# A change to a kernel

A Trainium2 kernel in raw Bass. Each change is traced through the code before it is run; then its result is given, and at the end why.

## The inputs

From the reference program:

~~~python
kernel_name = 'mk_gnn_resnorm_d2_gnn_r8_173e5e'
~~~

The reference program's inputs, by name, type and shape:

~~~text
x: float32 [6250, 128]
src: int32 [200000]
dst: int32 [200000]
L0_gnn_W1: float32 [128, 128]
L0_gnn_b1: float32 [128]
L0_gnn_W2: float32 [256, 128]
L0_gnn_b2: float32 [128]
L0_gnn_W3: float32 [128, 128]
L0_gnn_b3: float32 [128]
L1_gnn_W1: float32 [128, 128]
L1_gnn_att_src1: float32 [128]
L1_gnn_att_dst1: float32 [128]
L1_gnn_b1: float32 [128]
L1_gnn_W2: float32 [128, 128]
L1_gnn_att_src2: float32 [128]
L1_gnn_att_dst2: float32 [128]
L1_gnn_b2: float32 [128]
~~~

## The kernel

This version passes the check below. Parts that the changes do not touch are left out, as marked.

~~~python
from contextlib import ExitStack
import concourse.bass as bass
from concourse import mybir
from concourse.alu_op_type import AluOpType as ALU
F32 = mybir.dt.float32
I32 = mybir.dt.int32
BF16, I16 = mybir.dt.bfloat16, mybir.dt.int16
ACT = mybir.ActivationFunctionType
AX_X = mybir.AxisListType.X
P = 128
BIG = 1.0e30
SLOPE = 0.2
EPS = 1e-5
class Tally:
    def __init__(self, sem):
        self.sem, self.n = sem, 0
    def up(self, n=1):
        self.n += n
        return self.sem
def cut(total, size, small):
    at, groups = 0, []
    while at < total:
        step = size if total - at >= size + small else min(small, total - at)
        groups.append((at, at + step))
        at += step
    return groups
def short(k0, k1):
    cuts = [k0] + [k for k in range(k0 + 3, k1 - 1, 2)] + [k1]
    return list(zip(cuts, cuts[1:]))
def totals(slots, amounts):
    so_far, out = {}, []
    for slot, amount in zip(slots, amounts):
        so_far[slot] = so_far.get(slot, 0) + amount
        out.append(so_far[slot])
    return out
def edge_network(nc, t, out):
    N, F = t["x"].shape
    L = t["src"].shape[1]
    NB = -(-N // P)
    NP = NB * P
    FULL, REST = N // P, N % P
    G, RING, RINGB, RINGO, AHEAD = 8, 3, 4, 3, 2
    G1, RING1, PIECE = 8, 3, 7
    PIECES = -(-NB // PIECE)
    W = F + 2
    batches = [(k, min(k + 7, NB)) for k in range(0, NB, 7)]
    B = len(batches)
# ... lines 48 to 52 left out
    CB = -(-L // P)
    BL = CB * P
    WINDOWS = NP + P
    P_compact = nc.dram_tensor("P_compact", (WINDOWS, F), F32).ap()
    rank_rows = nc.dram_tensor("rank_rows", (2, P * BL), BF16).ap()
    first_ranks = nc.dram_tensor("first_ranks", (1, P * CB), I32).ap()
    Q_table = nc.dram_tensor("Q_table", (NP, F), F32).ap()
    H_table = nc.dram_tensor("H_table", (NP, W), F32).ap()
    run_max = nc.dram_tensor("run_max", (P * L, F), F32).ap()
    run_sum = nc.dram_tensor("run_sum", (P * L, W), F32).ap()
    bounds_table = nc.dram_tensor("bounds_table", (NP, 2), F32).ap()
    ad_edges = nc.dram_tensor("ad_edges", (P * L, 1), F32).ap()
    with ExitStack() as ctx:
        def sb(name, shape, dt=F32):
            return ctx.enter_context(nc.sbuf_tensor(name, shape, dt))
        def sem(name):
            return ctx.enter_context(nc.semaphore(name))
        def nodes(flat, width):
            return flat[:, 0:NB * width].rearrange("p (k f) -> p k f", f=width)
# ... lines 72 to 75 left out
        code_bias = sb("code_bias", [P, PIECES])
        code, block_at = sb("code", [P, PIECES, P], I16), sb("block_at", [P, PIECE, P], BF16)
        ident_b = sb("ident_b", [P, P], BF16)
        block_at_i = sb("block_at_i", [P, PIECE], I32)
        src_row = sb("src_row", [P, 3, P], I32)
        one_src, one_rows = sb("one_src", [1, P], I32), sb("one_rows", [P, W])
# ... lines 82 to 95 left out
        before = sb("before", [P, 1], I32)
        first_rank, first_rank_i = sb("first_rank", [P, CB]), sb("first_rank_i", [P, CB], I32)
        total, iota_col = sb("total", [P, 2]), sb("iota_col", [P, 1])
        first_row = pair[0:1, :, :].rearrange("p s l -> p (s l)").bitcast(I32)
        onto, scanned, m1T = (work[:, NP + a * 512:NP + b * 512].rearrange("p (s e) -> p s e", e=512)
                              for a, b in ((0, 3), (3, 5), (5, 7)))
        weights = {n: sb(n, [P, w]) for n, w in (
# ... lines 103 to 116 left out
        zero_wide = sb("zero_wide", [P, L // 3])
        zero_tile = zero_wide[:, 0:W]
        assert L % 3 == 0
        r = {n: sb("r_" + n, [P, P]) for n in ("dfirst", "dlast", "link", "rs", "ma", "ms", "l", "cc")}
        state, state_shift = sb("state", [P, P]), sb("state_shift", [P, 3, P])
        fix, fix_s, fix_i = sb("fix", [P, W]), sb("fix_s", [P, 5]), sb("fix_i", [P, 1], I32)
        first_start_i, first_bounds = sb("first_start_i", [P, 1], I32), sb("first_bounds", [P, 2])
        bounds_sb, fix_f = sb("bounds_sb", [P, NB, 2]), sb("fix_f", [P, 3])
        two = sb("two", [P, 2, NB])
        stats, moments = sb("stats", [P, NB, 6]), sb("moments", [P, NB, 2])
        dcol = sb("dcol", [P, 2])
        gz, gl = sb("gz", [P, 2, 2, G1 + 1]), sb("gl", [P, 2, G1 + 1])
        gl_pairs = gl[:, :, :].rearrange("p r c -> p (r c)")[:, 1:1 + 2 * G1].rearrange("p (r c) -> p r c", c=G1)
        gw = sb("gw", [P, 2, 2, G1])
        ad_first = sb("ad_first", [P, 1])
        ps = [ctx.enter_context(nc.psum_tensor(f"ps{i}", [P, 512], F32)) for i in range(8)]
        blocks_ps = ps[2][:, :].bitcast(BF16)[:, 0:PIECE * P].rearrange("p (k e) -> p k e", e=P)
        dst_rows = ring_a[:, :].bitcast(I32)[:, 0:NP].rearrange("p (k e) -> p k e", e=P)
        below = ring_a[:, 0:NP].rearrange("p (k e) -> p k e", e=P)
        p_stage, q_stage = nodes(tab_flat, F), nodes(ring_b, F)
        q_ring = ring_a[:, 0:RING * G * F].rearrange("p (s g f) -> p s g f", s=RING, f=F)
        w_ring = turned[:, 0:RING * G * F].rearrange("p (s g f) -> p s g f", s=RING, f=F)
        b_ring = ring_b[:, :].bitcast(BF16)[:, 0:RINGB * 2 * G * P].rearrange("p (s r e) -> p s r e", s=RINGB, r=2)
        o_ring = tab_flat[:, 0:RINGO * G * F].rearrange("p (s g f) -> p s g f", s=RINGO, f=F)
        beside = {n: x[:, :].bitcast(BF16)[:, 2 * a:] for n, x, a in (
            ("q", ring_a, RING * G * F), ("w", turned, RING * G * F), ("b", ring_b, RINGB * G * P),
            ("dst", dst_i, 8), ("ad", ad_wide, 0))}
        q_split = [beside[n][:, a * 3 * PIECE * F:(a + 1) * 3 * PIECE * F].rearrange("p (k s f) -> p k s f", s=3, f=F)
                   for n, a in (("b", 0), ("ad", 0), ("dst", 0), ("w", 1), ("w", 0), ("q", 1), ("q", 0))]
        q_hot = [beside[n][:, a:a + PIECE * P].rearrange("p (k e) -> p k e", e=P)
                 for n, a in (("q", 6 * PIECE * F), ("w", 6 * PIECE * F), ("b", 3 * PIECE * F), ("b", 4 * PIECE * F))]
        q_rests = [work[:, NP + a * 512:NP + a * 512 + PIECE * F].rearrange("p (k f) -> p k f", f=F) for a in (3, 5)]
        q_blocks_ps = ps[6][:, :].bitcast(BF16)[:, 0:PIECE * P].rearrange("p (k e) -> p k e", e=P)
        assert NB == PIECE * PIECES
        E0, E1 = nodes(ring_a, F), nodes(ring_a, W)
        turned1 = ring_b[:, 0:NP]
        rest_space = pair[:, :, :].rearrange("p s l -> p (s l)").bitcast(F32)
        h_ring = ring_a[:, 0:RING1 * G1 * W].rearrange("p (s g f) -> p s g f", s=RING1, f=W)
        r_ring = ring_b[:, 0:RING1 * G1 * W].rearrange("p (s g f) -> p s g f", s=RING1, f=W)
        hot_space = [x[:, RING1 * G1 * W:NB * W].bitcast(BF16)[:, 0:4 * PIECE * P].rearrange("p (c k e) -> p c k e", c=4, e=P)
                     for x in (ring_a, ring_b)]
        flat = t["dst"].rearrange("p l -> (p l)")
        flat_dst = flat.rearrange("(c e) -> c e", e=P)
        flat_src = t["src"].rearrange("p l -> (p l)").rearrange("(c e) -> c e", e=P)
        quads = [(g, a, min(4, j1 - j0 - a)) for g, (j0, j1) in enumerate(groups) for a in range(0, j1 - j0, 4)]
        NQ = len(quads)
        last_of = {g: i for i, (g, a, n) in enumerate(quads)}
        ROUND = RING * 2
        ROUNDS = sum(n == 4 and j1 - j0 == G for (g, a, n) in quads for j0, j1 in [groups[g]]) // ROUND
        assert RING == 3 and all(groups[g] == (g * G, g * G + G) for g in range(RING * ROUNDS))
        q_picks = {RING * r + RING - 1: r - 2 for r in range(2, ROUNDS)}
        NQPICK = len(q_picks)
        pieces_after = {1: (0, 1), 2: (2,), 3: (3, 4), 4: (5,), 5: (6,)}
        by_product = [g for g, (j0, j1) in enumerate(groups1) if j1 - j0 == G1 and g >= 2]
        picks = {g: i for i, g in enumerate(by_product)}
        NPICK = len(by_product)
        TURN, SHARE = 12, 12
        TURNS = (NPICK - RING1) // TURN
        by_row = [TURN * (i + 1) + RING1 for i in range(TURNS)]
        assert SHARE * (TURN - 1) >= P and all(g in picks for g in by_row) and TURN % RING1 == 0
        q_value = totals([g % RING for g in range(NG)], [16 * (j1 - j0 - (g in q_picks)) for g, (j0, j1) in enumerate(groups)])
        w_value = totals([g % RING for g in range(NG)], [16 * (j1 - j0) for j0, j1 in groups])
        b_value = totals([g % RINGB for g in range(NG)], [16] * NG)
        o_value = totals([g % RINGO for g in range(NG)], [16] * NG)
        by_dma = [(j0, j1 - (g in picks) - (g in by_row)) for g, (j0, j1) in enumerate(groups1)]
        h_value = totals([g % RING1 for g in range(NG1)] * 2, [16 * (j1 - j0) for j0, j1 in by_dma] * 2)
        r_value = totals([g % RING1 for g in range(NG1)] * 2, [16] * (2 * NG1))
        row_slot = [i % 2 for i in range(NQPICK)] + [i % 3 for i in range(NPICK)] * 2
        row_value = totals(row_slot, [16] * (NQPICK + 2 * NPICK))
        def node_value(b, use):
            k0, k1 = batches[b]
            return 16 * (k1 - k0) * use
# ... lines 189 to 200 left out
        w_landed = [sem(f"w_slot{i}") for i in range(RING)]
        b_landed = [sem(f"b_slot{i}") for i in range(RINGB)]
        h_landed = [sem(f"h_slot{i}") for i in range(RING1)]
        row_landed = [sem(f"src_row{i}") for i in range(3)]
# ... lines 205 to 221 left out
        dcol_made, dcol_spread, bounds_made, edge_consts = (
            sem(n) for n in ("dcol_made", "dcol_spread", "bounds_made", "edge_consts"))
        att_turned, att_t_copied, att_made, att_copied = (
            sem(n) for n in ("att_turned", "att_t_copied", "att_made", "att_copied"))
        q_high, q_rest, q_mid, q_low = (sem(n) for n in ("q_high", "q_rest", "q_mid", "q_low"))
        onto_made, placed, relued, multiplied, scan_done, turned_back, evacuated = (
            sem(n) for n in ("onto_made", "placed", "relued", "multiplied", "scan_done", "turned_back", "evacuated"))
        ones_made, spread_made, rooted, centred, normed, normed_late = (
            sem(n) for n in ("ones_made", "spread_made", "rooted", "centred", "normed", "normed_late"))
        bias_ended, proj_turned, proj_copied, proj_made, proj_att, proj_tab = (
            sem(n) for n in ("bias_ended", "proj_turned", "proj_copied", "proj_made", "proj_att", "proj_tab"))
        split_high, split_rest, split_mid, split_low = (
            sem(n) for n in ("split_high", "split_rest", "split_mid", "split_low"))
        coded, hot_made, picked, row_added, blocks_put = (
            sem(n) for n in ("coded", "hot_made", "picked", "row_added", "blocks_put"))
        scores_made, scores_exped, scaled, summed, tops_put = (
# ... lines 238 to 243 left out
        def sync_program(sync):
# ... lines 245 to 273 left out
            def load_windows(g, column, free):
                j0, j1 = groups[g]
                slot = g % RING
                if g >= RING:
                    sync.wait_ge(placed, free)
                for a in range(0, j1 - j0, 4):
                    n = min(4, j1 - j0 - a)
                    _, at = nc.values_load_multi_w_load_instructions(
                        first_row[0:1, bass.ds(column + a, n)], engines=[sync.engine], min_val=0, max_val=WINDOWS - P,
                        skip_runtime_bounds_check_because="ranks are below the number of nodes")
                    for i in range(n):
                        sync.dma_start(w_ring[:, slot, a + i, :], P_compact[bass.ds(at[i], P), :]).then_inc(w_landed[slot], 16)
# ... lines 286 to 296 left out
            def store_tables(pc):
                k0, k1 = batches[pc % B]
                sync.wait_ge(proj_tab, 3 * pc + 3)
                if pc == 0:
                    sync.wait_ge(ones_made, 1)
                sync.dma_start(H_table.rearrange("(k p) f -> p k f", p=P)[:, k0:k1, :], tab[:, k0:k1, :]).then_inc(h_stored, 16)
# ... lines 303 to 306 left out
            for layer in range(2):
                def load_src_row(column, slot, free):
                    sync.wait_ge(coded, free)
                    sync.dma_start(src_row[:, slot, :], t["srcL"][bass.ds(column, 1), :].to_broadcast([P, P])).then_inc(row_landed[slot], 16)
                def list_rows(column):
                    sync.dma_start(one_src[:, :], t["srcL"][bass.ds(column, 1), :]).then_inc(one_ready, 16)
                def fetch_rows(e0):
                    n = min(SHARE, P - e0)
                    _, row = nc.values_load_multi_w_load_instructions(
                        one_src[0:1, e0:e0 + n], engines=[sync.engine], min_val=0, max_val=NP - 1,
                        skip_runtime_bounds_check_because="sources are numbers of nodes")
                    for d in range(n):
                        sync.dma_start(one_rows[e0 + d:e0 + d + 1, :], H_table[bass.ds(row[d], 1), :]).then_inc(one_landed[layer], 16)
                def move_rows(g, landed):
                    sync.wait_ge(one_landed[layer], landed)
                    sync.dma_start(h_ring[:, g % RING1, G1 - 2, :], one_rows[:, :]).then_inc(one_ready, 16)
                def store_sums(g, column, n, sums, tops):
                    sync.wait_ge(summed, sums)
                    sync.wait_ge(tops_put, tops)
                    sync.dma_start(run_sum.rearrange("(p l) f -> p l f", p=P)[:, bass.ds(column, n), :],
                                   r_ring[:, g % RING1, 0:n, :]).then_inc(r_stored[g % RING1], 16)
                at0, step0 = NQPICK + layer * NPICK, layer * NG1
                ready0 = 16 + layer * 32 * TURNS
                def free_value(g):
                    return max(at0 + picks[g] - 2, at0)
                def plain_step(g):
                    j0, j1 = groups1[g]
                    if g + 4 in picks:
                        load_src_row(groups1[g + 4][1] - 1, picks[g + 4] % 3, free_value(g + 4))
                    store_sums(g, j0, j1 - j0, layer * L + j1, step0 + g + 1)
# ... lines 337 to 349 left out
                    def counted(by, value):
                        return (turn * RING1 + by) * (TURN // RING1) + (value - by * (TURN // RING1))
# ... lines 352 to 383 left out
        def pool_program(pool):
# ... lines 385 to 394 left out
            pool.iota(iota_col_i[:, :], pattern=[[0, 1]], base=0, channel_multiplier=1).then_inc(consts_made, 1)
            pool.iota(block_at_i[:, :], pattern=[[P, PIECE]], base=0, channel_multiplier=0).then_inc(consts_made, 1)
            pool.iota(next_i[:, :], pattern=[[P, NB]], base=1, channel_multiplier=1).then_inc(consts_made, 1)
            pool.wait_ge(hist_hot, 2)
# ... lines 399 to 407 left out
            def gather_q(g):
                j0, j1 = groups[g]
                if g >= RING:
                    pool.wait_ge(placed, last_of[g - RING] + 1)
                for j in range(j0, j1 - (g in q_picks)):
                    pool.indirect_dma_start(
                        out=q_ring[:, g % RING, j - j0, :], out_offset=None, in_=Q_table,
                        in_offset=bass.IndirectOffsetOnAxis(ap=srcT_i[:, j:j + 1], axis=0)).then_inc(q_landed[g % RING], 16)
# ... lines 416 to 423 left out
            for k in range(NB):
                pool.indirect_dma_start(
                    out=P_compact, out_offset=bass.IndirectOffsetOnAxis(ap=place_i[:, k:k + 1], axis=0),
                    in_=p_stage[:, k, :], in_offset=None, bounds_check=WINDOWS - 1, oob_is_err=False).then_inc(p_scattered, 16)
            for g in range(2, NG):
                gather_q(g)
# ... lines 430 to 434 left out
            def gather_ends(table, view):
                for b, (k0, k1) in enumerate(batches):
                    for k in range(k0, k1):
                        pool.indirect_dma_start(
                            out=view[:, k, :], out_offset=None, in_=table,
                            in_offset=bass.IndirectOffsetOnAxis(ap=end_i[:, k:k + 1], axis=0)).then_inc(node_rows[b], 16)
            def scatter_ad(pc):
                k0, k1 = batches[pc % B]
                pool.wait_ge(proj_att, 6 * (pc + 1))
                for k in range(k0, k1):
                    pool.indirect_dma_start(
                        out=ad_edges, out_offset=bass.IndirectOffsetOnAxis(ap=start_i[:, k:k + 1], axis=0),
                        in_=s["ad"][:, k:k + 1], in_offset=None, bounds_check=P * L - 1, oob_is_err=False).then_inc(ad_scattered, 16)
            for g in range(NG - RINGO, NG):
                pool.wait_ge(o_stored[g % RINGO], o_value[g])
# ... lines 450 to 485 left out
        def scalar_program(scalar):
            W2 = t["W2"]
            def column(name):
                return t[name].rearrange("(p a) -> p a", a=1)
            def row(name):
                return t[name].rearrange("(a f) -> a f", a=1).broadcast_to([P, F])
# ... lines 492 to 502 left out
            scalar.dma_start(ad_edges.rearrange("(p c l) a -> p c (l a)", p=P, c=3),
                             zero_wide[:, 0:L // 3].unsqueeze(1).to_broadcast([P, 3, L // 3])).then_inc(ad_zeroed, 16)
            scalar.dma_start(P_compact.rearrange("(p c l) f -> p c (l f)", p=P, c=WINDOWS // P // 2),
                             zero_wide[:, 0:2 * F].unsqueeze(1).to_broadcast([P, WINDOWS // P // 2, 2 * F])).then_inc(compact_zeroed, 16)
            for q, k0 in enumerate(range(0, NB, 4)):
                n = min(4, NB - k0) * P
# ... lines 509 to 522 left out
            def q_piece_high(n):
                c = PIECES - 1 - n
                if c == 0:
                    scalar.wait_ge(q_rest, 3)
                scalar.activation(q_split[c][:, :, 0, :], q_stage[:, c * PIECE:(c + 1) * PIECE, :], ACT.Copy).then_inc(q_high, 1)
            scalar.wait_ge(q_copied, -(-NB // 2))
            scalar.wait_ge(rows_counted, B)
# ... lines 530 to 537 left out
            def load_q_row(at):
                if at >= 2:
                    scalar.wait_ge(coded, at - 1)
                j = (RING * (at + 3)) * G - 1
                scalar.dma_start(src_row[:, row_slot[at], :], flat_src[j:j + 1, :].to_broadcast([P, P])).then_inc(row_landed[row_slot[at]], 16)
            def code_row(at):
                scalar.wait_ge(row_landed[row_slot[at]], row_value[at])
                if at:
                    scalar.wait_ge(hot_made, at * PIECES)
                for c in range(PIECES - 1):
                    scalar.activation(code[:, c, :], src_row[:, row_slot[at], :], ACT.Identity, bias=code_bias[:, c:c + 1])
                c = PIECES - 1
                scalar.activation(code[:, c, :], src_row[:, row_slot[at], :], ACT.Identity, bias=code_bias[:, c:c + 1]).then_inc(coded, 1)
            def relu_quad(i):
                g, a, n = quads[i]
                b = i % 2
                if i >= 2:
                    scalar.wait_ge(multiplied, i - 1)
                scalar.wait_ge(placed, i + 1)
                scalar.activation(m1T[:, b, 0:n * P], ps[b][:, 0:n * P], ACT.Relu).then_inc(relued, 1)
            def evacuate(i):
                g, a, n = quads[i]
                if a == 0 and g >= RINGO:
                    scalar.wait_ge(o_stored[g % RINGO], o_value[g - RINGO])
                scalar.wait_ge(turned_back, i + 1)
                scalar.activation(o_ring[:, g % RINGO, a:a + n, :],
                                  ps[4 + i % 2][:, 0:n * P].rearrange("p (c f) -> p c f", f=F), ACT.Copy).then_inc(evacuated, 1)
            def load_ranks(g):
                j0, j1 = groups[g]
                if g >= RINGB:
                    scalar.wait_ge(onto_made, last_of[g - RINGB] + 1)
                    scalar.wait_ge(scan_done, last_of[g - RINGB] + 1)
                scalar.dma_start(b_ring[:, g % RINGB, :, 0:(j1 - j0) * P],
                                 rank_rows[:, j0 * P:j1 * P].unsqueeze(0).to_broadcast([P, 2, (j1 - j0) * P])).then_inc(b_landed[g % RINGB], 16)
            def store_max(g):
                j0, j1 = groups[g]
                scalar.wait_ge(evacuated, last_of[g] + 1)
                scalar.dma_start(run_max.rearrange("(c p) f -> p c f", p=P)[:, j0:j1, :],
                                 o_ring[:, g % RINGO, 0:j1 - j0, :]).then_inc(o_stored[g % RINGO], 16)
# ... lines 577 to 597 left out
            def root(at, n):
                scalar.wait_ge(spread_made, n + 1)
                scalar.activation(s["rstd"][:, at], s["rstd"][:, at], ACT.Sqrt).then_inc(rooted, 1)
            def normalise(k0, k1, n):
                scalar.wait_ge(centred, n + 1)
                for k in range(k0, k1):
                    scalar.activation(x_sb[:, k, :], x_sb[:, k, :], ACT.Identity, bias=s["centre"][:, k:k + 1],
                                      scale=s["rstd"][:, k:k + 1]).then_inc(normed, 1)
# ... lines 606 to 629 left out
                def code_of(g):
                    code_row(NQPICK + layer * NPICK + picks[g])
# ... lines 632 to 670 left out
        def vector_program(vector):
            vector.wait_ge(consts_made, 1)
            vector.tensor_copy(digit_row[:, :], iota_i[:, :]).then_inc(dve.up(), 1)
            vector.wait_ge(cf_loaded, 32)
            vector.tensor_scalar(cf_part[:, 0, :], cf_i[:, :], P - 1, None, ALU.bitwise_and).then_inc(dve.up(), 1)
            vector.tensor_scalar(cf_part[:, 1, :], cf_i[:, :], 7, None, ALU.logical_shift_right).then_inc(dve.up(), 1)
            vector.wait_ge(dve.sem, dve.n)
            vector.tensor_copy(cf_f[:, :, :], cf_part[:, :, :]).then_inc(dve.up(), 1)
            vector.wait_ge(dve.sem, dve.n)
            vector.tensor_tensor(hot_high, digit_row[:, 0:NB].unsqueeze(1).to_broadcast([P, CB, NB]),
                                 cf_f[:, 1, :].unsqueeze(2).to_broadcast([P, CB, NB]), ALU.is_equal).then_inc(hist_hot, 1)
            vector.tensor_tensor(hot_low, digit_row[:, :].unsqueeze(1).to_broadcast([P, CB, P]),
                                 cf_f[:, 0, :].unsqueeze(2).to_broadcast([P, CB, P]), ALU.is_equal).then_inc(hist_hot, 1)
            vector.wait_ge(consts_made, 8)
            vector.tensor_copy(iota_row[:, :], iota_i[:, :]).then_inc(dve.up(), 1)
            vector.wait_ge(hist_done, 1)
            vector.tensor_copy(s["cnt"][:, :], ps[0][:, 0:NB]).then_inc(cnt_made, 1)
            def count_up(o, call):
                vector.wait_ge(counted, 2 * call)
                vector.tensor_copy(s["s0"][:, :], ps[2][:, 0:NB]).then_inc(dve.up(), 1)
                vector.wait_ge(dve.sem, dve.n)
                vector.tensor_tensor_scan(s["base"][:, :], ones[:, 0:NB], s["s0"][:, :], 0.0, ALU.mult, ALU.add).then_inc(dve.up(), 1)
                vector.wait_ge(dve.sem, dve.n)
                vector.tensor_tensor(s["base"][:, :], s["base"][:, :], s["s0"][:, :], ALU.subtract).then_inc(dve.up(), 1)
                vector.wait_ge(dve.sem, dve.n)
                vector.tensor_tensor(o, ps[1][:, 0:NB], s["base"][:, :], ALU.add).then_inc(dve.up(), 1)
                vector.wait_ge(dve.sem, dve.n)
# ... lines 698 to 702 left out
            vector.memset(bias["c2"][:, F:W], 0.0).then_inc(bias_ended, 1)
            vector.tensor_copy(block_at[:, :, :], block_at_i[:, :].unsqueeze(2).to_broadcast([P, PIECE, P])).then_inc(dve.up(), 1)
            vector.tensor_copy(ident_b[:, :], ident[:, :]).then_inc(dve.up(), 1)
            for c in range(PIECES):
                vector.tensor_scalar(code_bias[:, c:c + 1], iota_col_i[:, :], -1.0, float(-c * PIECE * P), ALU.mult, ALU.add).then_inc(dve.up(), 1)
            vector.tensor_copy(iota_col[:, :], iota_col_i[:, :]).then_inc(dve.up(), 1)
            vector.wait_ge(dve.sem, dve.n)
            vector.wait_ge(w_loaded, 16 * 15)
            vector.tensor_tensor(weights["Wpq"][:, 0:F], weights["W2a"][:, :], weights["W2b"][:, :], ALU.subtract).then_inc(folded, 1)
            vector.tensor_copy(weights["Wpq"][:, F:2 * F], weights["W2b"][:, :]).then_inc(folded, 1)
            def count_rows(b):
                k0, k1 = batches[b]
                vector.wait_ge(node_rows[b], node_value(b, 1))
                for a, e in short(k0, k1):
                    vector.tensor_tensor(below[:, a:e, :], dst_rows[:, a:e, :],
                                         next_n[:, a:e].unsqueeze(2).to_broadcast([P, e - a, P]), ALU.is_lt).then_inc(dve.up(), 1)
                for a, e in short(k0, k1):
                    vector.wait_ge(dve.sem, dve.n)
                    counted_part = vector.tensor_reduce(s["s0"][:, a:e], below[:, a:e, :], AX_X, ALU.add)
                counted_part.then_inc(rows_counted, 1)
# ... lines 723 to 729 left out
            vector.wait_ge(dve.sem, dve.n)
            vector.tensor_scalar(pair[:, 1, :], fresh[:, :], -BIG, None, ALU.mult).then_inc(pair_made, 1)
            for a, e in spans:
                vector.tensor_tensor_scan(rank[:, a:e], ones[:, 0:1].to_broadcast([P, e - a]), fresh[:, a:e],
# ... lines 734 to 742 left out
            vector.tensor_tensor(pair[:, 0, :].rearrange("p (c e) -> p c e", e=P), by_chunk,
                                 first_rank[:, :].unsqueeze(2).to_broadcast([P, CB, P]), ALU.subtract).then_inc(pair_made, 1)
            vector.tensor_scalar(first_rank_i[:, :], first_rank[:, :], total[:, 1:2], -1.0, ALU.add, ALU.add).then_inc(pair_made, 1)
            count_rows(1)
            for q, k0 in enumerate(range(0, NB, 2)):
# ... lines 748 to 750 left out
                vector.tensor_tensor(p_stage[:, k0:k0 + n, :], both[:, :, 0, :],
                                     bias["b2"][:, :].unsqueeze(1).to_broadcast([P, n, F]), ALU.add).then_inc(p_added, 1)
                if q % 6 == 5:
                    count_rows(2 + q // 6)
# ... lines 755 to 761 left out
            vector.wait_ge(dve.sem, dve.n)
            vector.tensor_tensor(s["empty"][:, :], s["ends"][:, :], s["starts"][:, :], ALU.is_equal).then_inc(dve.up(), 1)
            vector.wait_ge(dve.sem, dve.n)
            vector.tensor_scalar(s["negE"][:, :], s["empty"][:, :], -BIG, None, ALU.mult).then_inc(dve.up(), 1)
            vector.scalar_tensor_tensor(out=s["s0"][:, :], in0=s["empty"][:, :], scalar=1.0e6, in1=s["starts"][:, :],
                                        op0=ALU.mult, op1=ALU.add).then_inc(dve.up(), 1)
# ... lines 768 to 778 left out
            vector.wait_ge(dve.sem, dve.n)
            vector.tensor_scalar(s["s3"][:, :], s["s3"][:, :], -1.0, None, ALU.add).then_inc(dve.up(), 1)
            vector.wait_ge(dve.sem, dve.n)
            vector.tensor_copy(place_i[:, :], s["s3"][:, :]).then_inc(place_made, 1)
# ... lines 783 to 788 left out
            vector.wait_ge(dve.sem, dve.n)
            vector.tensor_scalar(neg[:, 1:L], neg[:, 1:L], -BIG, None, ALU.mult).then_inc(dve.up(), 1)
            vector.tensor_copy(dcol[:, 0:1], dst_i[:, 0:1]).then_inc(dcol_made, 1)
            vector.tensor_copy(dcol[:, 1:2], dst_i[:, L - 1:L]).then_inc(dcol_made, 1)
# ... lines 793 to 798 left out
            vector.wait_ge(dve.sem, dve.n)
            vector.tensor_tensor(r["link"][:, 1:P], r["dfirst"][:, 1:P], r["dlast"][:, 0:P - 1], ALU.is_equal).then_inc(dve.up(), 1)
            vector.tensor_tensor(r["cc"][:, :], r["dfirst"][:, :], r["dlast"][:, :], ALU.is_equal).then_inc(dve.up(), 1)
            vector.wait_ge(dve.sem, dve.n)
            vector.tensor_tensor(r["link"][:, :], r["link"][:, :], r["cc"][:, :], ALU.mult).then_inc(dve.up(), 1)
            vector.wait_ge(dve.sem, dve.n)
            vector.tensor_scalar(r["link"][:, :], r["link"][:, :], -1.0, BIG, ALU.add, ALU.mult).then_inc(dve.up(), 1)
            for n in range(PIECES + 1):
                if n < PIECES:
                    c = PIECES - 1 - n
                    vector.wait_ge(q_high, n + 1)
                    if n >= 2:
                        vector.wait_ge(q_low, n - 1)
                    for a, e in short(0, PIECE):
                        left = vector.tensor_tensor(q_rests[n % 2][:, a:e, :], q_stage[:, c * PIECE + a:c * PIECE + e, :],
                                                    q_split[c][:, a:e, 0, :], ALU.subtract)
                    left.then_inc(q_rest, 1)
                if n >= 1:
                    c = PIECES - n
                    vector.wait_ge(q_mid, n)
                    for a, e in short(0, PIECE):
                        left = vector.tensor_tensor(q_split[c][:, a:e, 2, :], q_rests[(n - 1) % 2][:, a:e, :], q_split[c][:, a:e, 1, :],
                                                    ALU.subtract)
                    left.then_inc(q_low, 1)
            for layer in range(2):
                vector.wait_ge(att_turned, layer + 1)
                vector.tensor_copy(weights["Wt"][:, :], ps[6][:, 0:P]).then_inc(att_t_copied, 1)
                vector.wait_ge(att_made, layer + 1)
                vector.tensor_copy(conv_w[layer][:, F:W], ps[7][:, 0:2]).then_inc(att_copied, 1)
            def spread_ranks(i):
                g, a, n = quads[i]
                if i >= 3:
                    vector.wait_ge(placed, i - 2)
                vector.wait_ge(b_landed[g % RINGB], b_value[g])
                vector.tensor_scalar(onto[:, i % 3, 0:n * P], b_ring[:, g % RINGB, 0, a * P:(a + n) * P],
                                     iota_col[:, 0:1], None, ALU.is_equal).then_inc(onto_made, 1)
            def scan_quad(i):
                g, a, n = quads[i]
                b = i % 2
                if i >= 2:
                    vector.wait_ge(turned_back, i - 1)
                if i >= 1:
                    vector.wait_ge(scan_done, i)
                vector.wait_ge(multiplied, i + 1)
                initial = scanned[:, 1 - b, quads[i - 1][2] * P - 1:quads[i - 1][2] * P] if i else 0.0
                vector.tensor_tensor_scan(
                    scanned[:, b, 0:n * P], b_ring[:, g % RINGB, 1, a * P:(a + n) * P], ps[2 + b][:, 0:n * P],
                    initial, ALU.add, ALU.max).then_inc(scan_done, 1)
            def q_one_hots(at, c):
                vector.wait_ge(coded, at + 1)
                if c >= 4:
                    vector.wait_ge(picked, at * PIECES + c - 3)
                elif at:
                    vector.wait_ge(picked, (at - 1) * PIECES + (c + 5 if c + 4 < PIECES else c + 1))
                vector.tensor_tensor(q_hot[c % 4], code[:, c:c + 1, :].to_broadcast([P, PIECE, P]), q_blocks_ps, ALU.is_equal).then_inc(hot_made, 1)
            def add_q_parts(at):
                vector.wait_ge(placed, ROUND * (at + 2))
                vector.wait_ge(picked, (at + 1) * PIECES)
                vector.tensor_reduce(q_ring[:, RING - 1, G - 1, :], ps[7][:, 0:3 * F].rearrange("p (s f) -> p f s", s=3),
                                     AX_X, ALU.add).then_inc(row_added, 1)
            spread_ranks(0)
            for i in range(NQ + 1):
                turn, step = divmod(i, ROUND)
                if i + 1 < NQ:
                    spread_ranks(i + 1)
                if i >= 1:
                    scan_quad(i - 1)
                if i == ROUND:
                    vector.wait_ge(blocks_put, PIECE)
                if step == 0 and 2 <= turn < NQPICK + 2:
                    add_q_parts(turn - 2)
                if 1 <= turn <= NQPICK:
                    for c in pieces_after.get(step + 1, ()):
                        q_one_hots(turn - 1, c)
            def spread_of(k0, k1):
                for k in range(k0, k1):
                    vector.bn_stats(stats[:, k, :], x_sb[:, k, :]).then_inc(dve.up(), 1)
                vector.wait_ge(dve.sem, dve.n)
                for k in range(k0, k1):
                    vector.bn_aggr(moments[:, k, :], stats[:, k, :]).then_inc(dve.up(), 1)
                vector.wait_ge(dve.sem, dve.n)
                vector.tensor_scalar(s["rstd"][:, k0:k1], moments[:, k0:k1, 1], EPS, None, ALU.add).then_inc(spread_made, 1)
            def centre(k0, k1, n):
                at = slice(k0, k1)
                vector.wait_ge(rooted, n + 1)
                vector.reciprocal(s["rstd"][:, at], s["rstd"][:, at]).then_inc(dve.up(), 1)
                vector.wait_ge(dve.sem, dve.n)
                vector.scalar_tensor_tensor(out=s["centre"][:, at], in0=moments[:, at, 0], scalar=-1.0,
                                            in1=s["rstd"][:, at], op0=ALU.mult, op1=ALU.mult).then_inc(centred, 1)
            def project(pc):
                k0, k1 = batches[pc % B]
                for q, (c0, n) in enumerate(triples7[pc % B]):
                    blk = ps[2 + q % 2][:, 0:n * W].rearrange("p (k f) -> p k f", f=W)
                    vector.wait_ge(proj_made, 3 * pc + q + 1)
                    vector.tensor_copy(tab[:, c0:c0 + n, F + 1], blk[:, :, F]).then_inc(proj_att, 1)
                    vector.tensor_copy(s["ad"][:, c0:c0 + n], blk[:, :, F + 1]).then_inc(proj_att, 1)
                rest = rest_space[:, 0:(k1 - k0) * W].rearrange("p (k f) -> p k f", f=W)
                vector.wait_ge(split_high, pc + 1)
                for a, e in short(k0, k1):
                    left = vector.tensor_tensor(rest[:, a - k0:e - k0, :], tab[:, a:e, :], split[:, a:e, 0, :], ALU.subtract)
                left.then_inc(split_rest, 1)
                vector.wait_ge(split_mid, pc + 1)
# ... lines 901 to 905 left out
            vector.tensor_copy(first_start_i[:, :], b0).then_inc(dve.up(), 1)
            vector.tensor_scalar(fix_f[:, 2:3], iota_col[:, :], float(L), None, ALU.mult).then_inc(dve.up(), 1)
            vector.tensor_scalar(fix_f[:, 1:2], b1, float(L), None, ALU.subtract).then_inc(dve.up(), 1)
            vector.wait_ge(dve.sem, dve.n)
            vector.tensor_tensor(fix_f[:, 0:1], b0, fix_f[:, 2:3], ALU.is_ge).then_inc(dve.up(), 1)
# ... lines 911 to 915 left out
            vector.wait_ge(dve.sem, dve.n)
            vector.tensor_scalar(fix_f[:, 0:1], fix_f[:, 0:1], -1.0, None, ALU.add).then_inc(dve.up(), 1)
            vector.wait_ge(dve.sem, dve.n)
            vector.tensor_copy(fix_i[:, :], fix_f[:, 0:1]).then_inc(dve.up(), 1)
# ... lines 920 to 938 left out
            for layer in range(2):
# ... lines 940 to 949 left out
                keep = ring_b[:, 0:L]
                vector.tensor_scalar(keep, neg[:, :], 0.0, None, ALU.is_ge).then_inc(dve.up(), 1)
                vector.tensor_copy(ad_exp[:, 0:1], ad_first[:, :]).then_inc(dve.up(), 1)
                vector.wait_ge(dve.sem, dve.n)
# ... lines 954 to 957 left out
                def pick(g, c):
                    at = NQPICK + layer * NPICK + picks[g]
                    k0, k1 = c * PIECE, min((c + 1) * PIECE, NB)
                    vector.wait_ge(coded, at + 1)
                    if at:
                        vector.wait_ge(picked, (at - 1) * PIECES + c + 1)
                    vector.tensor_tensor(hot_space[c // 4][:, c % 4, 0:k1 - k0, :], code[:, c:c + 1, :].to_broadcast([P, k1 - k0, P]),
                                         blocks_ps[:, 0:k1 - k0, :], ALU.is_equal).then_inc(hot_made, 1)
                def add_parts(g):
                    at = NQPICK + layer * NPICK + picks[g]
                    parts = ps[at % 2][:, 0:3 * W].rearrange("p (s f) -> p f s", s=3)
                    vector.wait_ge(picked, (at + 1) * PIECES)
                    vector.tensor_reduce(h_ring[:, g % RING1, G1 - 1, :], parts, AX_X, ALU.add).then_inc(row_added, 1)
                previous = zero_tile[:, 0:F + 1]
                vector.memset(gz[:, :, :, :], 0.0).then_inc(dve.up(), 1)
                vector.wait_ge(dve.sem, dve.n)
                vector.wait_ge(blocks_put, PIECE * (layer + 2))
                pn = G1
                for g, (j0, j1) in enumerate(groups1):
# ... lines 977 to 998 left out
                    vector.tensor_tensor(gw[:, par, :, 0:n], gl_pairs[:, :, 0:n],
                                         gl[:, 1:2, 1:n + 1].to_broadcast([P, 2, n]), ALU.subtract).then_inc(dve.up(), 1)
                    vector.wait_ge(dve.sem, dve.n)
                    vector.tensor_tensor(gw[:, par, 1, 0:n], gw[:, par, 1, 0:n], ngs, ALU.add).then_inc(scores_made, 1)
# ... lines 1003 to 1059 left out
                vector.wait_ge(dve.sem, dve.n)
                vector.tensor_scalar(sc[:, 3:5], sc[:, 0:2], sc[:, 2:3], None, ALU.subtract).then_inc(fix_scored, 1)
                vector.wait_ge(fix_exped, layer + 1)
                vector.tensor_scalar(fix[:, 0:F + 1], fix[:, 0:F + 1], sc[:, 3:4], None, ALU.mult).then_inc(fix_made, 1)
                vector.wait_ge(fix_made, 3 * layer + 1)
                vector.scalar_tensor_tensor(out=fix[:, 0:F], in0=ps[4][:, 0:F], scalar=sc[:, 4:5], in1=fix[:, 0:F],
# ... lines 1066 to 1068 left out
                for b, (k0, k1) in enumerate(batches):
# ... lines 1070 to 1078 left out
                    vector.wait_ge(dve.sem, dve.n)
                    vector.tensor_tensor(both, both, top.unsqueeze(1).to_broadcast([P, 2, n]), ALU.subtract).then_inc(end_scored, 1)
                    vector.wait_ge(end_exped, u + 1)
                    vector.tensor_tensor(s["s3"][:, at], E1[:, at, F], end_score, ALU.mult).then_inc(dve.up(), 1)
# ... lines 1083 to 1086 left out
                    vector.wait_ge(dve.sem, dve.n)
                    vector.tensor_tensor(both, both, s["s3"][:, at].unsqueeze(1).to_broadcast([P, 2, n]), ALU.mult).then_inc(end_weighed, 1)
                    vector.wait_ge(end_weighed, u + 1)
                    for k in range(k0, k1):
# ... lines 1091 to 1094 left out
                    if layer == 0:
                        for a, e in short(k0, k1):
                            left = vector.tensor_tensor(E1[:, a:e, 0:F], E1[:, a:e, 0:F],
                                                        bias["c1"][:, :].unsqueeze(1).to_broadcast([P, e - a, F]), ALU.add)
                        left.then_inc(out_summed, 1)
                    if layer == 0:
# ... lines 1101 to 1113 left out
                    def normalise_late(b):
                        vector.wait_ge(centred, B + b + 1)
                        for k in range(batches[b][1] - late_of[b], batches[b][1]):
                            vector.tensor_scalar(x_sb[:, k, :], x_sb[:, k, :], s["rstd"][:, k:k + 1], s["centre"][:, k:k + 1],
                                                 ALU.mult, ALU.add).then_inc(normed_late, 1)
# ... lines 1119 to 1121 left out
        def tensor_program(tensor):
# ... lines 1123 to 1127 left out
            def count_up(values):
                tensor.matmul(ps[1][:, 0:NB], lhsT=tri[:, :], rhs=values, start=True, stop=True).then_inc(counted, 1)
                tensor.matmul(ps[2][:, 0:NB], lhsT=ones[:, :], rhs=values, start=True, stop=True).then_inc(counted, 1)
# ... lines 1131 to 1149 left out
                tensor.matmul(ps[2 + q % 2][:, 0:n], lhsT=weights["W1"][:, :], rhs=turned[:, c0:c0 + n],
                              start=True, stop=True).then_inc(h_made, 1)
            tensor.wait_ge(total_made, 1)
            tensor.matmul(ps[0][:, 0:1], lhsT=tri[:, :], rhs=total[:, 0:1], start=True, stop=True).then_inc(total_summed, 1)
            tensor.wait_ge(h_biased, -(-NP // 512))
            tensor.wait_ge(folded, 2)
            tensor.wait_ge(pair_made, 3)
            for q, k0 in enumerate(range(0, NB, 2)):
                n = min(2, NB - k0)
                if q >= 4:
                    tensor.wait_ge(q_copied, q - 3)
                for i in range(n):
                    m = tensor.matmul(ps[4 + q % 4][:, i * 256:(i + 1) * 256], lhsT=turned[:, (k0 + i) * P:(k0 + i + 1) * P],
                                      rhs=weights["Wpq"][:, :], start=True, stop=True)
                m.then_inc(pq_made, 1)
            tensor.wait_ge(ends_made, 1)
            tensor.matmul(ps[1][:, 0:NB], lhsT=shift[:, :], rhs=s["ends"][:, :], start=True, stop=False)
            tensor.matmul(ps[1][:, 1:NB], lhsT=wrap[:, :], rhs=s["ends"][:, 0:NB - 1], start=False, stop=True).then_inc(starts_made, 1)
            tensor.wait_ge(live_made, 1)
            count_up(s["cnt"][:, :])
            def spread(column, bank):
                return tensor.matmul(bank, lhsT=column.to_broadcast([P, P]), rhs=ident[:, :], start=True, stop=True)
            tensor.wait_ge(dcol_made, 2)
            tensor.wait_ge(place_made, 1)
            spread(dcol[:, 0:1], ps[0][:, 0:P]).then_inc(dcol_spread, 1)
            spread(dcol[:, 1:2], ps[1][:, 0:P]).then_inc(dcol_spread, 1)
            tensor.wait_ge(q_copied, -(-NB // 2))
            for layer in range(2):
                if layer:
                    tensor.wait_ge(att_copied, 1)
                tensor.transpose(ps[6][:, 0:P], conv_w[layer][:, 0:F], ident[:, :]).then_inc(att_turned, 1)
                tensor.wait_ge(att_t_copied, layer + 1)
                tensor.matmul(ps[7][:, 0:2], lhsT=weights["Wt"][:, :], rhs=att_cols[layer][:, :], start=True, stop=True).then_inc(att_made, 1)
            def place(q, count, i, landed, loaded, added):
                g, a, n = quads[q]
                if q >= 2:
                    tensor.wait_ge(relued, count[i - 1])
                tensor.wait_ge(q_landed[g % RING], landed)
                tensor.wait_ge(w_landed[g % RING], loaded)
                tensor.wait_ge(onto_made, count[i + 1])
                if g in q_picks and a + n == G:
                    tensor.wait_ge(row_added, added)
                for c in range(n):
                    piece = ps[q % 2][:, c * P:(c + 1) * P]
                    tensor.matmul(piece, lhsT=q_ring[:, g % RING, a + c, :], rhs=ident[:, :], start=True, stop=False, is_transpose=True)
                    m = tensor.matmul(piece, lhsT=w_ring[:, g % RING, a + c, :], rhs=onto[:, q % 3, c * P:(c + 1) * P],
                                      start=False, stop=True)
                m.then_inc(placed, 1)
            def multiply(q, count, i):
                g, a, n = quads[q]
                b = q % 2
                if q >= 2:
                    tensor.wait_ge(scan_done, count[i - 1])
                tensor.wait_ge(relued, count[i + 1])
                tensor.matmul(ps[2 + b][:, 0:n * P], lhsT=weights["W3"][:, :], rhs=m1T[:, b, 0:n * P],
                              start=True, stop=True).then_inc(multiplied, 1)
            def turn_back(q, count, i):
                g, a, n = quads[q]
                b = q % 2
                if q >= 2:
                    tensor.wait_ge(evacuated, count[i - 1])
                tensor.wait_ge(scan_done, count[i + 1])
                for c in range(n):
                    m = tensor.transpose(ps[4 + b][:, c * P:(c + 1) * P], scanned[:, b, c * P:(c + 1) * P], ident[:, :])
                m.then_inc(turned_back, 1)
            def pick_piece(c, hot, added):
                if c == 0 and added is not None:
                    tensor.wait_ge(row_added, added)
                tensor.wait_ge(hot_made, hot)
                for k in range(PIECE):
                    m = tensor.matmul(ps[7][:, 0:3 * F], lhsT=q_hot[c % 4][:, k, :], rhs=q_split[c][:, k, :, :].rearrange("p s f -> p (s f)"),
                                      start=(c == 0 and k == 0), stop=(c == PIECES - 1 and k == PIECE - 1))
                m.then_inc(picked, 1)
            plain = range(NQ + 2)
            def step(i):
                if i < NQ:
                    g = quads[i][0]
                    place(i, plain, i, q_value[g], w_value[g], q_picks.get(g, 0) + 1)
                if 0 <= i - 1 < NQ:
                    multiply(i - 1, plain, i - 1)
                if i >= 2:
                    turn_back(i - 2, plain, i - 2)
            for i in range(ROUND):
                step(i)
            tensor.wait_ge(att_copied, 2)
            for k in range(PIECE):
                tensor.transpose(q_blocks_ps[:, k, :], block_at[:, k, :], ident_b[:, :]).then_inc(blocks_put, 1)
            tensor.wait_ge(q_low, PIECES)
            for i in range(ROUND, 2 * ROUND):
                step(i)
                for c in pieces_after.get(i - ROUND, ()):
                    pick_piece(c, c + 1, None)
            with tensor.Fori(2, ROUNDS - 1) as turn:
                loaded, fewer = tensor.snap(turn * (16 * G) + 16 * G), tensor.snap(turn * (16 * G - 16) + 16 * (G + 1))
                added, made = tensor.snap(turn - 1), tensor.snap(turn * PIECES - PIECES)
                at = tensor.snap(turn * ROUND)
                count = {c: tensor.snap(at + c) for c in range(-3, ROUND + 1)}
                for p in range(ROUND):
                    q = 2 * ROUND + p
                    place(q, count, p, fewer if quads[q][0] in q_picks else loaded, loaded, added)
                    multiply(q - 1, count, p - 1)
                    turn_back(q - 2, count, p - 2)
                    for c in pieces_after.get(p, ()):
                        pick_piece(c, made + (c + 1), added)
            for i in range(ROUND * (ROUNDS - 1), NQ + 2):
                step(i)
            def project(pc, source):
                for q, (c0, n) in enumerate(quads7[pc % B]):
                    if pc:
                        tensor.wait_ge(proj_copied, 2 * (pc - 1) + q + 1)
                    for i in range(n):
                        m = tensor.transpose(ps[6 + q][:, i * P:(i + 1) * P], source[:, c0 + i, 0:F], ident[:, :])
                    m.then_inc(proj_turned, 1)
                tensor.wait_ge(proj_copied, 2 * pc + 2)
                for q, (c0, n) in enumerate(triples7[pc % B]):
                    if q == 2:
                        tensor.wait_ge(proj_tab, 3 * pc + 1)
                    elif pc:
                        tensor.wait_ge(proj_tab, 3 * pc - (1 if q else 0))
                    for i in range(n):
                        piece = ps[2 + q % 2][:, i * W:(i + 1) * W]
                        if pc >= B:
                            tensor.matmul(piece, lhsT=ident[:, 0:1].to_broadcast([P, P]), rhs=bias["c2"][:, :], start=True, stop=False)
                        m = tensor.matmul(piece, lhsT=turned1[:, (c0 + i) * P:(c0 + i + 1) * P], rhs=conv_w[pc // B][:, :],
                                          start=pc < B, stop=True)
                    m.then_inc(proj_made, 1)
            tensor.wait_ge(att_copied, 2)
            for b in range(B):
                tensor.wait_ge(normed, 7 * (b + 1))
                project(b, x_sb)
            for layer in range(2):
                tensor.wait_ge(split_low, B * (layer + 1))
                tensor.wait_ge(proj_tab, 3 * B * (layer + 1))
                for k in range(PIECE):
                    tensor.transpose(blocks_ps[:, k, :], block_at[:, k, :], ident_b[:, :]).then_inc(blocks_put, 1)
                def pick(parity, added, hot):
                    tensor.wait_ge(row_added, added)
                    for c in range(PIECES):
                        k0, k1 = c * PIECE, min((c + 1) * PIECE, NB)
                        tensor.wait_ge(hot_made, hot[c])
                        for k in range(k0, k1):
                            m = tensor.matmul(ps[parity][:, 0:3 * W], lhsT=hot_space[c // 4][:, c % 4, k - k0, :],
                                              rhs=split[:, k, :, :].rearrange("p s f -> p (s f)"),
                                              start=(k == 0), stop=(k == NB - 1))
                        m.then_inc(picked, 1)
# ... lines 1295 to 1321 left out
_NAMES = {"x": "x", "srcT": "src", "src": "src", "srcL": "src", "dst": "dst", "W1": "L0_gnn_W1", "b1": "L0_gnn_b1", "W2": "L0_gnn_W2",
# ... lines 1323 to 1325 left out
def kernel(**inputs):
# ... lines 1327 to 1329 left out
    N, F = inputs["x"].shape
    E = inputs["src"].shape[0]
    L = -(-E // 128)
    nc = bacc.Bacc("TRN2", target_bir_lowering=False, num_devices=1)
    arrays, aps = {}, {}
    for short, name in _NAMES.items():
# ... lines 1336 to 1343 left out
        aps[short] = nc.dram_tensor(f"in_{short}", a.shape, mybir.dt.from_np(a.dtype), kind="ExternalInput").ap()
    out = nc.dram_tensor("out", (N, F), F32, kind="ExternalOutput").ap()
# ... lines 1346 to 1349 left out
~~~

## The check

Each version is built for the chip and then run in the instruction-level simulator with its race detector on. The run must end, and the outputs must be finite and agree with the reference within bounds. A version can fail by a data race, a semaphore race, a deadlock, NaN or inf, wrong values, a read of memory that it has not written, or a refusal by the build. The simulator fills memory that was never written with NaN and refuses most reads of bytes that still belong to an earlier tile.

## Change 1, to the kernel above

~~~diff
--- before.py
+++ after.py
@@ -147,6 +147,7 @@
                  for n, a in (("q", 6 * PIECE * F), ("w", 6 * PIECE * F), ("b", 3 * PIECE * F), ("b", 4 * PIECE * F))]
         q_rests = [work[:, NP + a * 512:NP + a * 512 + PIECE * F].rearrange("p (k f) -> p k f", f=F) for a in (3, 5)]
         q_blocks_ps = ps[6][:, :].bitcast(BF16)[:, 0:PIECE * P].rearrange("p (k e) -> p k e", e=P)
+        number_ps = ps[6][:, PIECE * P // 2:PIECE * P // 2 + 1]
         assert NB == PIECE * PIECES
         E0, E1 = nodes(ring_a, F), nodes(ring_a, W)
         turned1 = ring_b[:, 0:NP]
@@ -830,8 +831,8 @@
                 if i >= 3:
                     vector.wait_ge(placed, i - 2)
                 vector.wait_ge(b_landed[g % RINGB], b_value[g])
-                vector.tensor_scalar(onto[:, i % 3, 0:n * P], b_ring[:, g % RINGB, 0, a * P:(a + n) * P],
-                                     iota_col[:, 0:1], None, ALU.is_equal).then_inc(onto_made, 1)
+                vector.tensor_tensor(onto[:, i % 3, 0:n * P], b_ring[:, g % RINGB, 0, a * P:(a + n) * P],
+                                     number_ps.to_broadcast([P, n * P]), ALU.is_equal).then_inc(onto_made, 1)
             def scan_quad(i):
                 g, a, n = quads[i]
                 b = i % 2
@@ -856,6 +857,8 @@
                 vector.wait_ge(picked, (at + 1) * PIECES)
                 vector.tensor_reduce(q_ring[:, RING - 1, G - 1, :], ps[7][:, 0:3 * F].rearrange("p (s f) -> p f s", s=3),
                                      AX_X, ALU.add).then_inc(row_added, 1)
+            vector.tensor_copy(number_ps, iota_col[:, :]).then_inc(dve.up(), 1)
+            vector.wait_ge(dve.sem, dve.n)
             spread_ranks(0)
             for i in range(NQ + 1):
                 turn, step = divmod(i, ROUND)
~~~

### Trace

1. Hunk 1 adds the view `number_ps`, ps[6] fp32 column 7·128//2 = 448, one column wide. Hunk 2 turns `spread_ranks` from a `tensor_scalar` with SBUF pointer `iota_col` into a `tensor_tensor` whose second input is that PSUM column broadcast to n·128. Hunk 3 adds a VectorE copy of `iota_col` into `number_ps` and a wait on `dve`, ahead of `spread_ranks(0)`.

2. Does column 448 overlap the block numbers? `q_blocks_ps` takes bf16 0:896 of ps[6], bytes 0..1791 of each partition. Column 448 covers bytes 1792..1795, below the 2048 limit. The seven bf16 transposes each write 128 elements, an even count starting at multiples of 256 bytes. No byte of column 448 is written by them. The start flag clears bits and not data, so VectorE still reads its value.

3. Are the operands legal? The write to `number_ps` is fp32, 4-byte and aligned. The `tensor_tensor` has one SBUF input (bf16 ranks) and one PSUM input, within the one-PSUM-input limit. `ones[:, 0:1].to_broadcast([P, e - a])` is the same kind of view. Partition p compares against p in both forms, so `onto` gets the same values.

4. Is the value there before its first read? `iota_col` is written much earlier and followed by `vector.wait_ge(dve.sem, dve.n)`. The new copy increments `dve.up()` and the next line waits for it. That closes the read after write.

5. Can the new write meet an earlier user of ps[6]? The projection used ps[4 + q % 4]; TensorE waits `q_copied` before `tensor.transpose(ps[6][:, 0:P], ...)`. VectorE waits `att_turned` 2, copies ps[6], and then waits `att_made` 2 before the new copy. `place(0)` through `place(5)` use ps[0] and ps[1], multiply ps[2] and ps[3], turn-back ps[4] and ps[5]. ScalarE in this loop reads ps[0], ps[1], ps[4] and ps[5]. The write is ordered.

6. Who else touches bank 6 while `spread_ranks` reads it? ROUND = 3·2 = 6. TensorE does `step(0)` to `step(5)`, waits `att_copied` 2 (already reached), and then runs seven `tensor.transpose(q_blocks_ps[:, k, :], ...)` into ps[6]. Those have no wait on a `spread_ranks` of their own. What they inherit is the waits inside steps 0..5.

7. First trips. `place(5)` waits `onto_made` 6, so `spread_ranks(0)` to `spread_ranks(5)` have finished before the transposes. `multiply(4)` waits `relued` 5 and `scan_done` 3. `turn_back(3)` waits `scan_done` 4, meaning `scan_quad(3)`, issued in VectorE trip i = 4. Nothing there waits for `onto_made` 7 or `scan_done` 5.

8. VectorE trip i = 5 issues `spread_ranks(6)`: `wait_ge(placed, 4)` and the ring wait on `b_landed`, neither tied to `blocks_put`. It then runs `scan_quad(4)`, waiting `multiplied` 5. Trip i = 6 issues `spread_ranks(7)` with `placed` 5 and `scan_quad(5)` with `multiplied` 6, and only then `if i == ROUND: vector.wait_ge(blocks_put, PIECE)`. So reads of ps[6] by spreads 6 and 7 have no order against the seven writes in either direction. However, `scan_quad(5)` waits `multiplied` 6, from `step(6)`, which follows the transposes; this orders the scan, not the two earlier spreads.

9. Does timing bring them together? After `scan_done` 4, `spread_ranks(6)` may start, and the same value releases `turn_back(3)`, four transposes, then the seven block transposes. A 512-element fp32 pass takes several hundred nanoseconds, and spread 7 follows one scan later. An overlap with at least one is plausible. The Trainium skill's PSUM page says that two engines on one bank and quadrant at once collide even at disjoint columns, so guarding must be by bank. The disjoint column of step 2 does not protect this.

10. Later trips. In the steady loop TensorE writes ps[7] for picks and no longer ps[6]; VectorE's `q_one_hots` and spreads both only read ps[6] on one engine. The next ps[6] writer is `project`, `ps[6 + q]`, which with four blocks covers column 448. TensorE reaches it only after `place(NQ - 1)`, which needed the last `onto_made`. That place is safe.

11. Does the new wait risk a deadlock? It follows VectorE's own copy, which waits for nothing new. All other counts of `onto_made` keep one increment per quad, so semaphore values stand.

12. Values, legality and waits come out sound. The fault left is the bank shared between the unordered VectorE reads of quads 6 and 7 and TensorE's block transposes into ps[6]. The forecast is a PSUM bank conflict reported as a race; the residual doubt is whether the detector judges disjoint columns by bank.

Verdict before the run: it fails with a data race (chance of passing: 14 in 100).

### Result

The version failed with a data race.

~~~text
PsumBankConflict: PSUM bank conflict (core 0): PE WRITE(ps6) and the earlier DVE READ(ps6) both use PSUM bank 6, partitions 0-31, and nothing orders them: the earlier instruction is DVE instruction #204 and engine PE is only synchronized with DVE instructions through #203.
Prior Instruction I-33143 : DVE TensorTensor wait:S[b_slot3]>=16 out=[dt.float32@work_set+6272:[[9856, 128], [1, 512]]] in=[dt.bfloat16@ring_b_set+6144:[[12740, 128], [1, 512]], dt.float32@ps6_set+448:[[512, 128], [0, 512]]] op=AluOpType.is_equal  update:S[onto_made]++1
Current Instruction I-63458 :  PE Matmult wait:S[att_copied]>=2 out=[dt.bfloat16@ps6_set:[[1024, 128], [1, 128]]] in=[dt.bfloat16@ident_b_set:[[128, 128], [1, 128]], dt.bfloat16@block_at_set:[[896, 128], [1, 128]]] start_tensor_calc=True stop_tensor_calc=True is_transpose=True tile_size=(128, 128) tile_position=(0, 0)  update:S[blocks_put]++1
~~~

## Trying a fix

Step 8 found this. DVE #204 is `spread_ranks(6)`: `b_slot3` means group 3, +6272 means onto slot 0. PE reaches only #203 before the first `blocks_put` transpose. TensorE must wait for spreads 6 and 7, so `onto_made` 8; later spreads already follow `blocks_put`.

~~~diff
--- before.py
+++ after.py
@@ -1235,4 +1235,5 @@
             for i in range(ROUND):
                 step(i)
+            tensor.wait_ge(onto_made, ROUND + 2)
             tensor.wait_ge(att_copied, 2)
             for k in range(PIECE):
~~~

ROUND + 2 is 8, so spreads 0 to 7 finish before bank 6 is written; spread 8 follows VectorE's `blocks_put` wait. No cycle arises: spread 7 needs `placed` 5, and scan 4 before it needs `multiplied` 5, both from steps up to 5. Group 3's ranks were already needed by `place(6)`, before anything else in step 6. The remaining doubt is a second fault hidden behind this one, perhaps in the simulator's handling of column 448 after the start flags. Chance of passing: 88 in 100.

The patched version passed the check.

The pass bears out that waiting for `onto_made` 8 orders the bank; the patched version was not run on a chip. The patch cures the fault and gives up the overlap of spreads 6 and 7 with the block transposes. The run does not test a wait for 7 alone. VectorE could instead take its `blocks_put` wait ahead of `spread_ranks(6)`, in trip ROUND - 1; that was not run.

## Why change 1 failed

The rule comes from the message and from the Trainium skill's PSUM page: accesses by two engines to one bank and quadrant must be ordered, even in disjoint columns. Before the change `spread_ranks` took `iota_col` from SBUF, and `q_one_hots`, which reads ps[6] in this loop, came after the wait for `blocks_put`. On a chip an overlap raises an error and can return wrong data to the read of `number_ps`.

The trace in hindsight. The forecast was right, and steps 6 to 8 decided it; recounted, they hold. Quad 7, unordered by the same count, is not named by the message, and the patched version orders it along with quad 6.

Step 10's "with four blocks covers column 448" rests on `quads7`, whose definition is left out, and step 9's overlap is an estimate. The result settles the doubt in step 12: the detector judges by bank, since the write covers bf16 columns 0 to 127 and the read is at fp32 column 448.

To carry over. When a change puts a constant into spare columns of a PSUM bank, list every access, read or write, by another engine to that bank in the same quadrants and check that waits order it against the write of the constant and each new read, because disjoint columns do not separate two engines.
